# adaLN block: windowed distance attention with top-k selection and routed experts

A Trainium2 kernel in raw Bass, and a series of changes to it. Each change is traced through the code, then its result is given.

The kernel handles 8 batches of 1024 tokens as 64 chunks of 128, after a prelude that loads the weights, forms the modulation and projects the queries into `qT_all`. Each engine runs the same `steps` loop, in which one step works on several chunks at different pipeline stages. The tensor engine builds masked distances in the four `psD` banks, first with `masks` (`start=True`) and then with `distances` (`start=False`). The scalar and vector engines turn these into `key`, thresholds, `infl` and weights, and later stages form attention, a second normalisation and the expert product. Buffers are reused by chunk index, and counting semaphores order every access across engines as well as dependent instructions on the scalar, vector and gpsimd engines.

## The inputs

The reference program's inputs, by name, type and shape:

~~~text
L0_attn_x: float32 [8, 1024, 128]
L0_attn_enc_q: float32 [8, 128, 16]
L0_attn_enc_v: float32 [8, 128, 16]
L0_attn_metric_w1: float32 [128, 64]
L0_attn_metric_b1: float32 [64]
L0_attn_metric_w2: float32 [64, 128]
L0_attn_metric_b2: float32 [128]
L0_attn_base_metric: float32 [8, 16]
L0_attn_hebb_U: float32 [8, 16, 4]
L0_attn_hebb_V: float32 [8, 4, 16]
L0_attn_decoder: float32 [128, 128]
L0_ffn_Wr: float32 [8, 128]
L0_ffn_A: float32 [8, 64, 128]
L0_ffn_Bw: float32 [8, 128, 64]
L0_c: float32 [8, 128]
L0_wmod: float32 [128, 768]
~~~

## The kernel

This version passes the check below. Parts that the changes do not touch are left out, as marked.

~~~python
from contextlib import ExitStack
import struct
import numpy as np
import concourse.bass as bass
from concourse import mybir
ALU = mybir.AluOpType
ACT = mybir.ActivationFunctionType
F32 = mybir.dt.float32
BF16 = mybir.dt.bfloat16
AX_X = mybir.AxisListType.X
P = 128
NB, T, D = 8, 1024, 128
NH, HD = 8, 16
WIN, TOPK = 64, 32
RANK = 4
NE, ER = 8, 64
NR, NG = 4, 2
TP = T + WIN
CH = P
NCH = NB * T // CH
CPB = T // CH
HALF = 512
VD = HD + 1
HW = WIN // 2
QH0 = WIN
QW = 2 * HD
B0 = WIN + QW
PW = B0 + WIN
SW = 3 * B0
NBLK = T // WIN + 1
VP = 2 * VD
NT = 17
BIG = 1e30
GONE = -3e38
KEEP = -16.0
EPS_LN = 1e-5
GATE2 = 0.2 * 0.2
C_ID = 0
C_MASK = C_ID + P
C_OWN = C_MASK + PW + 2
C_ROW = C_OWN + 2 * CH
C_SELN = C_ROW + 3
C_SELQ = C_SELN + NG * NH
C_SELE = C_SELQ + NR * HD
C_BLK = C_SELE + HD
C_EXP = C_BLK + NG * NR
C_END = C_EXP + NE * ER
# ... lines 48 to 80 left out
def counting():
    jp, j = np.arange(WIN)[:, None], np.arange(WIN)[None, :]
    eye, after = (jp == j).astype(np.float32), (jp >= j).astype(np.float32)
    below, equal = 97.0 * eye - 1.0, 33.0 * eye - after
    m = np.zeros((P, 2, P), np.float32)
    for a in range(2):
        rows = slice(a * WIN, (a + 1) * WIN)
        m[rows, 0, rows] = 0.5 * (equal - below)
        m[rows, 1, rows] = -0.5 * equal
    return m
def adaln_block(nc, x, encq, encv, w1, b1, w2, b2, base, hebu, hebv, dec, wr, amat, bmat, cin, wmod, consts, counts, out):
    ctx = ExitStack()
    def sb(name, shape, dt=F32):
        return ctx.enter_context(nc.sbuf_tensor(name, shape, dt))
    def sem(name):
        return ctx.enter_context(nc.semaphore(name))
    with ctx:
# ... lines 98 to 197 left out
        psD = ctx.enter_context(nc.psum_tensor("psD", [P, 4, 512], F32))
        psW = ctx.enter_context(nc.psum_tensor("psW", [P, 2, 512], F32))
        psC = ctx.enter_context(nc.psum_tensor("psC", [P, 512], F32))
        psX = ctx.enter_context(nc.psum_tensor("psX", [P, 512], F32))
# ... lines 202 to 321 left out
        def need(eng, s, value):
            if value > 0:
                eng.wait_ge(s, value)
        ROWS_IN = 16 * (NR + NG + NG)
        FIRST, LAST = -3, NCH + 3
        def steps(step, routing=None):
            for i in range(FIRST, LAST + 1):
                if routing and i <= 1:
                    routing(i)
                step(i)
        def there(k):
            return 0 <= k < NCH
        def gates_with(k):
            return k // CPB if k % CPB == 1 else None
        def expert_with(k):
            return k // CPB if k % CPB == 3 else None
        def column(k):
            return k * CH + (k // CPB) * WIN
        def new_blocks(k):
            c = k % CPB
            return [2 * c + n for n in range(3) if n or c == 0]
        block = ctx.enter_context(nc.Block())
        @block.sync
        def _(sync):
# ... lines 346 to 354 left out
            for dst, src in ((encv_sb, encv), (w1_sb, w1), (b1_sb, b1), (w2_sb, w2), (b2_sb, b2), (base_sb, base),
                             (hebu_sb, hebu), (hebv_sb, hebv), (dec_sb, dec), (wr_sb, wr), (a_sb, amat), (b_sb, bmat)):
                sync.dma_start(dst[:], src).then_inc(wts_in, 16)
            sync.dma_start(count_f.rearrange("p (m j) -> p m j", m=2), counts).then_inc(count_in, 16)
            sync.dma_start(x0_sb[:], x.rearrange("(b t) d -> b t d", b=NB)[:, 0, :]).then_inc(wts_in, 16)
            for n0 in range(4, 2 * NB, 4):
                for u in range(4):
# ... lines 362 to 365 left out
            def step(i):
                k = i + 3
                if there(k):
                    s, c0 = k % 2, column(k)
                    need(sync, dist_ready, k - 1)
                    for r in range(NR):
                        rows = slice(32 * r, 32 * r + HD + 1)
                        sync.dma_start(tst[rows, s], qT_all[rows, :, c0 + WIN:c0 + WIN + CH]).then_inc(rows_in[s], 16)
                    sync.wait_ge(nst_ready, k + 1)
                    sync.wait_ge(s_ready, k + 1)
                    for g in range(NG):
# ... lines 377 to 393 left out
            for s in range(2):
                sync.wait_ge(out_in[s], 16 * NCH // 2)
        @block.gpsimd
        def _(pool):
            links = [0]
            def link(ins):
                links[0] += 1
                ins.then_inc(pool_chain, 1)
                pool.wait_ge(pool_chain, links[0])
# ... lines 403 to 415 left out
            nc.gpsimd.tensor_copy(windows[:, :, :, 0:HD], con[:, C_SELE:C_SELE + HD].unsqueeze(1).unsqueeze(1)
                                  .broadcast_to([P, 2 * NG, 2, HD])).then_inc(ones_set, 1)
            nc.gpsimd.tensor_copy(ident_bf[:], ident).then_inc(bf_set, 1)
            nc.gpsimd.tensor_copy(mask_bf[:], con[:, C_MASK:C_MASK + PW + 2]).then_inc(bf_set, 1)
            pool.wait_ge(count_in, 16)
            nc.gpsimd.tensor_copy(count_bf[:].rearrange("p m j -> p (m j)"), count_f).then_inc(bf_set, 1)
            pool.wait_ge(wts_in, 16 * 13)
            pool.wait_ge(ones_set, 1)
            hk = NH * RANK
# ... lines 425 to 447 left out
            def step(i):
# ... lines 449 to 475 left out
                if there(i - 2) and i % 4 == 2:
                    four = (i - 2) // 4
                    pool.wait_ge(n2_ready, 4 * four + 4)
                    need(pool, hsc_ready, four)
                    nc.gpsimd.tensor_scalar(gat[:], n2[:, four % 2], GATE2, 0.1, ALU.is_gt, ALU.mult).then_inc(gat_ready, 1)
# ... lines 481 to 510 left out
                if there(k):
                    blk = 2 * (k % CPB)
                    pool.wait_ge(vst_ready, 2 * k + 2)
                    need(pool, c_ready, k - 1)
                    nc.gpsimd.tensor_tensor(vdif[:, k % 2], vst[:, blk + 1:blk + 3], vst[:, blk:blk + 2],
# ... lines 516 to 522 left out
        def _(act):
            act.preload_act_table_set("natural_log_exp_and_others")
            act.wait_ge(c_in, 32)
            nc.scalar.activation(ec[:], c_sb[:], ACT.Exp, scale=-1.0).then_inc(ec_ready, 1)
            act.wait_ge(bias_set, 7)
            def logvar(n, u):
                act.wait_ge(mv_ready, 4 * n + 4)
                nc.scalar.activation(rs_p[:, u], mv_p[:, u, :, 1], ACT.Ln, bias=bias[:, 0:1]).then_inc(lnv_p, 1)
            def invstd(n, u):
                act.wait_ge(lnv_p, n + 1)
                nc.scalar.activation(rs_p[:, u], rs_p[:, u], ACT.Exp, scale=-0.5).then_inc(rs_ready, 1)
            for n in range(2):
                logvar(n, n)
                invstd(n, n)
            act.wait_ge(pmod_ready, 1)
            nc.scalar.activation(modT[:].rearrange("p j b -> p (j b)"), psC[:, 0:6 * NB], ACT.Copy).then_inc(modT_ready, 1)
            act.wait_ge(pmod_ready, 2)
            for j in range(2):
                nc.scalar.activation(modn[:, j * 384:(j + 1) * 384], psW[0:NB, j, 0:384], ACT.Copy).then_inc(modn_ready, 1)
            act.wait_ge(modT_ready, 2)
            act.wait_ge(con_in, 16)
            def columns(n):
                return bass.ds((n // 2) * TP + WIN + (n % 2) * HALF, HALF)
            def to_hT(n, u):
                b = n // 2
                act.wait_ge(pT_ready, n + 1)
                nc.scalar.activation(hT_all[:, columns(n)], psW[:, u % 2], ACT.Identity, bias=modT[:, 0, bass.ds(b, 1)],
                                     scale=modT[:, 1, bass.ds(b, 1)]).then_inc(hT_ready, 1)
            def to_q(n, u):
                for g in range(NG):
                    act.wait_ge(pq_ready, 2 * n + g + 1)
                    nc.scalar.activation(qT_all[:, g, columns(n)], psD[:, 2 * (u % 2) + g], ACT.Relu,
                                         bias=con[:, C_ROW + 2:C_ROW + 3],
                                         accum_out=qsum[:, g, u % 2, bass.ds(n // 2, 1)]).then_inc(q_ready, 1)
            to_hT(0, 0)
            act.wait_ge(pheb_ready, 2)
            for g in range(NG):
                nc.scalar.activation(selheb[:, g, 1], psX[:, 256 + g * 64:320 + g * 64], ACT.Copy).then_inc(selheb_ready, 1)
            for s in range(2):
                windows = sst[:, s].rearrange("p g (n x) -> p g n x", n=3)[:, :, 0:2, QH0:B0]
                heb = psX[:, 384:384 + NG * HD].rearrange("p (g e) -> p g e", g=NG)
                nc.scalar.activation(windows[:, :, :, HD:QW], heb.unsqueeze(2).broadcast_to([P, NG, 2, HD]),
                                     ACT.Copy).then_inc(selheb_ready, 1)
            logvar(2, 2)
            invstd(2, 2)
# ... lines 568 to 583 left out
            act.wait_ge(p0_ready, 1)
            nc.scalar.activation(z8[:, 0:2].rearrange("p a b -> p (a b)"), psW[0:NB, 1, 0:256], ACT.Copy).then_inc(r0_act, 1)
            nc.scalar.activation(z8[:, 2], psW[0:NB, 1, 256:384], ACT.Relu).then_inc(r0_act, 1)
            act.preload_act_table_set("natural_log_exp_and_others")
            act.wait_ge(z_ready, 1)
            nc.scalar.activation(sp[:, 1], sp[:, 0], ACT.Abs).then_inc(sp_act, 1)
            act.wait_ge(sp_act, 1)
            nc.scalar.activation(sp[:, 2], sp[:, 1], ACT.Exp, scale=-1.0).then_inc(sp_act, 1)
            act.wait_ge(r0_dve, 1)
            nc.scalar.activation(s8[:, 2], s8[:, 1], ACT.Ln).then_inc(r0_act, 1)
            act.wait_ge(r0_act, 3)
            nc.scalar.activation(s8[:, 3], s8[:, 2], ACT.Exp, scale=-0.5).then_inc(r0_act, 1)
            act.wait_ge(sp_dve, 1)
            nc.scalar.activation(sp[:, 4], sp[:, 3], ACT.Ln).then_inc(sp_act, 1)
            def routing(i):
                if i == -2:
                    act.wait_ge(r0_dve, 4)
                    nc.scalar.activation(s8[:, 7, 0:1], s8[:, 6, 1:2], ACT.Ln, bias=bias[0:NB, 0:1]).then_inc(r0_act, 1)
                    act.wait_ge(r0_act, 5)
                    nc.scalar.activation(s8[:, 7, 1:2], s8[:, 7, 0:1], ACT.Exp, scale=-0.5).then_inc(r0_act, 1)
                    act.wait_ge(r0_dve, 7)
                    nc.scalar.activation(s8[:, 11], s8[:, 8], ACT.Exp, bias=s8[:, 10, 0:1]).then_inc(r0_act, 1)
            def step(i):
                k = i - 4
                if there(k):
                    s = k % 2
                    act.wait_ge(mvc_ready, k + 1)
                    need(act, nc_ready, k - 1)
                    need(act, rs_done, k)
                    nc.scalar.activation(lv_c[:], mv_c[:, s, 1:2], ACT.Ln, bias=bias[:, 0:1]).then_inc(lnc_done, 1)
                    nc.scalar.activation(nm_c[:, s:s + 1], mv_c[:, s, 0:1], ACT.Copy, scale=-1.0).then_inc(nm_done, 1)
                    act.wait_ge(lnc_done, k + 1)
                    nc.scalar.activation(rs_c[:, s:s + 1], lv_c[:], ACT.Exp, scale=-0.5).then_inc(rs_done, 1)
                if there(i - 2) and i % 4 == 2:
                    four = (i - 2) // 4
                    act.wait_ge(n2_ready, 4 * four + 4)
                    need(act, rnn_ready, four)
                    nc.scalar.activation(lnn[:], n2[:, four % 2], ACT.Ln, bias=bias[:, 6:7]).then_inc(lnn_done, 1)
                    act.wait_ge(lnn_done, four + 1)
                    need(act, hsc_ready, four)
                    nc.scalar.activation(rnn[:], lnn[:], ACT.Exp, scale=-0.5).then_inc(rnn_ready, 1)
                k = i + 1
                if there(k):
                    act.wait_ge(dist_ready, k + 1)
                    need(act, pair_done, 2 * k)
                    need(act, osp_ready, k - 3)
                    nc.scalar.activation(qh[:, k % 4], pQH, ACT.Copy).then_inc(qhs_ready, 1)
                    need(act, diff_ready, k - 1)
                    need(act, xT_ready, k - 1)
                    nc.scalar.activation(key[:, k % 2].rearrange("p (h j) -> p h j", h=NH), pA, ACT.Relu).then_inc(outer_ready, 1)
                k = i - 2
                if there(k):
# ... lines 636 to 638 left out
                    for v in range(2):
                        rows = slice(v * WIN, (v + 1) * WIN)
                        nc.scalar.activation(cst[rows, k % 2].rearrange("p (r a) e -> p r (a e)", r=4), pc[rows, :, v],
                                             ACT.Copy).then_inc(cst_ready, 1)
                k = i - 1
                if there(k):
# ... lines 645 to 647 left out
                    nc.scalar.activation(fst[:, 1], pDT, ACT.Sign, bias=bias[:, 5:6]).then_inc(f_ready, 1)
                need(act, pnn_ready, min(i + 3, NCH))
                need(act, pn_ready, min(i + 4, NCH))
                k = i - 1
                if there(k):
# ... lines 653 to 657 left out
                    for a in range(2):
                        rows = slice(a * WIN, (a + 1) * WIN)
                        nc.scalar.activation(vst[rows, blocks[0]:blocks[0] + m, :, a * VD:a * VD + HD], pv[rows],
                                             ACT.Relu).then_inc(vst_ready, 1)
                k = i + 3
                if there(k):
                    s = k % 2
                    need(act, rows_in[s], ROWS_IN * (k // 2))
                    nc.scalar.activation(nst[:, s], pN, ACT.Copy).then_inc(nst_ready, 1)
                k = i + 2
                if there(k):
                    need(act, gat_ready, k // 4 - 1)
                    need(act, rnn_ready, k // 4 - 1)
                    nc.scalar.activation(n2[:, k // 4 % 2, k % 4 * NH:(k % 4 + 1) * NH], pNN, ACT.Copy,
                                         scale=-2.0).then_inc(n2_ready, 1)
                k = i - 4
                if there(k):
                    b = k // CPB
                    act.wait_ge(pn2_ready, k + 1)
                    act.wait_ge(att_ready, min(k + 2, NCH))
                    need(act, y_ready, k - 1)
                    nc.scalar.activation(h2T[:, k % 2], pN2, ACT.Identity, bias=modT[:, 3, b:b + 1],
                                         scale=modT[:, 4, b:b + 1]).then_inc(h2T_ready, 1)
                k = i - 3
                if there(k):
                    act.wait_ge(att_ready, k + 1)
                    need(act, y_ready, k - 1)
                    nc.scalar.activation(x2[:, k % 2], pAtt, ACT.Copy).then_inc(x2_ready, 1)
                k = i + 1
                if there(k):
                    act.wait_ge(d2_ready, k + 1)
                    if k:
                        act.wait_ge(dist_ready, min(k + 2, NCH))
                    need(act, pair_done, 2 * k)
                    high = key[:, k % 2].rearrange("p (h u j) -> p h u j", h=NH, u=2)[:, :, 1]
                    nc.scalar.activation(pHi, high, ACT.Copy, scale=-1.0).then_inc(hi_ready, 1)
                    e = infl[:, k % 2]
                    if k == 0:
                        act.wait_ge(r0_pe, 3)
                    act.wait_ge(xT_ready, k + 1)
                    need(act, w_ready, k - 1)
                    nc.scalar.activation(e, pXT, ACT.Ln, bias=bias[:, 1:2]).then_inc(ln_done, 1)
                    act.wait_ge(ln_done, k + 1)
                    nc.scalar.activation(e, e, ACT.Exp, scale=0.5).then_inc(root_done, 1)
                if there(i):
                    act.wait_ge(picked, 6 * i + 6)
                    need(act, w_ready, i)
                    if i == 0:
                        act.wait_ge(top_set, 2)
                    nc.scalar.activation(pHigh, top[:, 1].rearrange("p h n -> p (h n)"), ACT.Copy,
                                         scale=-1.0).then_inc(high_done, 1)
                k = i - 4
                if there(k):
                    act.wait_ge(y_ready, k + 1)
                    need(act, po_ready, min(k + 3, NCH))
                    need(act, out_in[k % 2], 16 * (k // 2))
                    nc.scalar.activation(yo[:, k % 2], pY, ACT.Copy).then_inc(yo_ready, 1)
                k = i - 2
                if there(k):
                    act.wait_ge(po_ready, k + 1)
                    need(act, att_ready, k - 1)
                    nc.scalar.activation(oT[:, k % 2], pO, ACT.Copy).then_inc(oT_ready, 1)
                k = i + 1
                if there(k):
                    e = infl[:, k % 2]
                    act.wait_ge(root_done, k + 1)
                    nc.scalar.activation(e, e, ACT.Exp, scale=-1.0).then_inc(infl_ready, 1)
            steps(step, routing)
        @block.vector
        def _(dve):
            links = [0]
            def link(ins):
                links[0] += 1
                ins.then_inc(dve_chain, 1)
                dve.wait_ge(dve_chain, links[0])
            v = nc.vector
            def stats(n, u):
                dve.wait_ge(xp_in[u], 16 * (n // 4) + 16)
                for c in range(4):
                    v.bn_stats(st_p[:, u, c], xp[:, u, c]).then_inc(st_ready, 1)
                for c in range(4):
                    dve.wait_ge(st_ready, 4 * n + c + 1)
                    v.bn_aggr(mv_p[:, u, c], st_p[:, u, c]).then_inc(mv_ready, 1)
            def normalise(n, u):
                dve.wait_ge(rs_ready, n + 1)
                need(dve, pT_ready, n - 1)
                for c in range(4):
                    last = v.tensor_scalar(xn[:, u % 2, c], xp[:, u, c], mv_p[:, u, c, 0:1],
                                           rs_p[:, u, c:c + 1], ALU.subtract, ALU.mult)
                last.then_inc(xn_ready, 1)
            def every_8th(b):
                dve.wait_ge(q_ready, 4 * b + 4)
                v.tensor_reduce(qsum8[:, :, bass.ds(b, 1)], qT_all[:, :, bass.ds(b * TP + WIN, T // 8, step=8)],
                                AX_X, ALU.add).then_inc(qsum8_ready, 1)
# ... lines 752 to 764 left out
            stats(3, 3)
            dve.wait_ge(modn_ready, 2)
            gview = modn.rearrange("b (u v d) -> b u v d", u=2, v=3)[:, :, 2]
            link(v.tensor_scalar(gsgn, gview, 0.0, 2.0, ALU.is_ge, ALU.mult))
# ... lines 769 to 774 left out
            for g in range(NG):
                v.tensor_copy(selheb[:, g, 0], con[:, C_SELQ:C_SELQ + NR * HD]).then_inc(selheb_ready, 1)
            for n in range(2, 4):
                stats(n + 2, (n + 2) % 4)
# ... lines 779 to 795 left out
            v.scalar_tensor_tensor(out=sig[:], in0=qsum8[:], scalar=0.5 * 8 / T, in1=sig[:], op0=ALU.mult,
                                   op1=ALU.add).then_inc(sig_ready, 1)
            dve.wait_ge(wts_in, 16 * 13)
            dve.wait_ge(pm2_ready, 1)
            z = sp[:, 0].rearrange("p (g b) -> p g b", g=NG)
# ... lines 801 to 846 left out
            def routing(i):
                if i == -1:
                    dve.wait_ge(r0_pe, 4)
                    lg = s8[:, 8]
                    link(v.tensor_copy(lg, psX[0:NB, 144:144 + NE]))
                    link(v.max(s8[:, 9], lg))
                    v.tensor_scalar(s8[:, 10, 0:1], s8[:, 9, 0:1], -1.0, None, ALU.mult).then_inc(r0_dve, 1)
                    link(v.tensor_scalar(s8[:, 12], lg, s8[:, 9, 1:2], None, ALU.is_gt))
                    link(v.tensor_scalar(s8[:, 13], lg, s8[:, 9, 1:2], None, ALU.is_equal))
                    link(v.tensor_copy(s8[:, 14], s8[:, 13]))
                    for sh in (1, 2, 4):
                        link(v.tensor_copy(s8[:, 15], s8[:, 14]))
                        link(v.tensor_tensor(s8[:, 14, sh:NE], s8[:, 14, sh:NE], s8[:, 15, 0:NE - sh], ALU.add))
                    link(v.tensor_reduce(s8[:, 16, 0:1], s8[:, 12], AX_X, ALU.add))
                    link(v.tensor_scalar(s8[:, 16, 1:2], s8[:, 16, 0:1], -1.0, 2.0, ALU.mult, ALU.add))
                    link(v.tensor_scalar(s8[:, 17], s8[:, 14], s8[:, 16, 1:2], None, ALU.is_le))
                    link(v.tensor_tensor(s8[:, 17], s8[:, 17], s8[:, 13], ALU.mult))
                    link(v.tensor_tensor(s8[:, 17], s8[:, 17], s8[:, 12], ALU.add))
                    dve.wait_ge(r0_act, 7)
                    link(v.tensor_tensor(s8[:, 18], s8[:, 11], s8[:, 17], ALU.mult))
                    link(v.tensor_reduce(s8[:, 19, 0:1], s8[:, 18], AX_X, ALU.add))
                    link(v.reciprocal(s8[:, 19, 1:2], s8[:, 19, 0:1]))
                    v.tensor_scalar(s8[:, 20], s8[:, 18], s8[:, 19, 1:2], None, ALU.mult).then_inc(r0_dve, 1)
            def gates(b):
                halves = "p (g x) -> p g x"
                v.tensor_tensor(dec_b[:, b].rearrange(halves, g=NG), dec_sb[:].rearrange(halves, g=NG), pGate[0],
                                ALU.mult).then_inc(gatew_ready, 1)
                v.tensor_copy(g_b[:, b].rearrange(halves, g=NG), pGate[1]).then_inc(gatew_ready, 1)
            def expert(b):
                g = g_b[:, b].rearrange("p (g x) -> p g x", g=NG)
                dve.wait_ge(gatew_ready, 2 * b + 2)
                v.tensor_tensor(g, g, pGate[2], ALU.mult).then_inc(gb_ready, 1)
            def pick(rnd, u):
                where = slice(8 * rnd + 1, 8 * rnd + 9)
                for h in range(NH):
                    last = v.max(top[:, u, h, where], low_high[:, u, h])
                last.then_inc(picked, 1)
            def drop(u):
                for h in range(NH):
                    last = v.match_replace(low_high[:, u, h], top[:, u, h, 1:9], low_high[:, u, h], GONE)
                last.then_inc(picked, 1)
            def spread_gates():
                dve.wait_ge(r0_pe, 6)
                v.tensor_copy(gate_er[:].rearrange("p k b -> p (k b)"), psX[:, 160:160 + 4 * NB]).then_inc(r0_dve, 1)
            def pairs(k):
                lo = key[:, k % 2].rearrange("p (h u j) -> p h u j", h=NH, u=2)[:, :, 0]
                dve.wait_ge(hi_ready, k + 1)
                need(dve, picked, 6 * k - 1)
                v.scalar_tensor_tensor(out=low_high[:, 0], in0=pHi, scalar=-1.0, in1=lo, op0=ALU.mult,
                                       op1=ALU.min).then_inc(pair_done, 1)
                need(dve, picked, 6 * k)
                v.scalar_tensor_tensor(out=low_high[:, 1], in0=lo, scalar=-1.0, in1=pHi, op0=ALU.mult,
                                       op1=ALU.min).then_inc(pair_done, 1)
            def step(i):
                if there(i):
                    dve.wait_ge(pair_done, 2 * i + 1)
                    need(dve, theta_ready, i)
                    pick(0, 0)
                    dve.wait_ge(pair_done, 2 * i + 2)
                    pick(0, 1)
                    dve.wait_ge(picked, 6 * i + 1)
                    drop(0)
                k = i + 1
                if there(k):
# ... lines 911 to 915 left out
                    e = key[:, k % 2].rearrange("p (h j) -> p h j", h=NH)
                    v.scalar_tensor_tensor(out=e, in0=pB, scalar=0.0, in1=e, op0=ALU.max, op1=ALU.min).then_inc(d2_ready, 1)
                k = i - 2
                if there(k):
# ... lines 920 to 953 left out
                if there(i):
                    dve.wait_ge(high_done, i + 1)
                    need(dve, diff_ready, i - 1)
                    v.tensor_tensor_scan(meet[:, i % 2].rearrange("p h n -> p (h n)"), pHigh,
                                         top[:, 0].rearrange("p h n -> p (h n)"), BIG, ALU.min, ALU.max).then_inc(theta_ready, 1)
            steps(step, routing)
        @block.tensor
        def _(pe):
            mm = nc.tensor.matmul
            pe.wait_ge(sil_ready, 1)
            for j in range(6):
                last = mm(psC[:, j * NB:(j + 1) * NB], wmod_sb[:, j * D:(j + 1) * D], sil[:], start=True, stop=True)
            last.then_inc(pmod_ready, 1)
            for j in range(2):
                last = mm(psW[0:NB, j, 0:384], sil[:], wmod_sb[:, j * 384:(j + 1) * 384], start=True, stop=True)
            last.then_inc(pmod_ready, 1)
            pe.wait_ge(con_in, 16)
            pe.wait_ge(wq_in, 16)
            pe.wait_ge(modn_ready, 2)
            def to_pT(n, u):
                pe.wait_ge(xn_ready, n + 1)
                need(pe, hT_ready, n - 1)
                for c in range(4):
                    last = nc.tensor.transpose(psW[:, u % 2, c * P:(c + 1) * P], xn[:, u % 2, c], ident)
                last.then_inc(pT_ready, 1)
            def to_pq(n, u):
                pe.wait_ge(hT_ready, n + 1)
                for g in range(NG):
                    mm(psD[:, 2 * (u % 2) + g], encq_sb[:, g],
                       hT_all[:, bass.ds((n // 2) * TP + WIN + (n % 2) * HALF, HALF)],
                       start=True, stop=True).then_inc(pq_ready, 1)
            to_pT(0, 0)
            to_pT(1, 1)
            pe.wait_ge(diag_ready, 2 * NG)
            for g in range(NG):
                mm(psX[:, 384 + g * HD:384 + (g + 1) * HD], udiag[:, g].rearrange("k r e -> k (r e)"), hebv_sb[:],
                   start=True, stop=True)
                mm(psX[:, 256 + g * 64:320 + g * 64], udiag[:, g].rearrange("k r e -> k (r e)"),
                   vdiag[:, g].rearrange("k r e -> k (r e)"), start=True, stop=True).then_inc(pheb_ready, 1)
            to_pq(0, 0)
            for n0 in range(1, 2 * NB - 4, 4):
                for u in range(4):
                    to_pT(n0 + u + 1, u)
                    to_pq(n0 + u, u + 1)
            for n in range(2 * NB - 3, 2 * NB):
                if n + 1 < 2 * NB:
                    to_pT(n + 1, n + 1)
                to_pq(n, n)
            def keep_clock(bank, width, times):
                for _ in range(times):
                    mm(bank[0:1, 0:NG * width].rearrange("p (g x) -> p g x", g=NG), ident_bf[:, 0:1],
                       mask_bf[:, 0:width].unsqueeze(1).broadcast_to([P, NG, width]), start=True, stop=True)
            pe.wait_ge(bf_set, 3)
            pe.wait_ge(modT_ready, 1)
            keep_clock(psC, PW, 14)
            pe.wait_ge(wts_in, 16 * 13)
            pe.wait_ge(sig_ready, 1)
            pe.wait_ge(selheb_ready, 2 * NG + 2)
            for g in range(NG):
                last = mm(psX[0:64, 0:NB], w1_sb[:, g], sig[:, g], start=(g == 0), stop=(g == NG - 1))
            last.then_inc(pm1_ready, 1)
            pe.wait_ge(q_ready, 4 * NB)
            first = slice(WIN, NB * TP, TP)
            for g in range(NG):
                o = psW[0:NB, 1, 0:256].rearrange("p (a r g e) -> p a r g e", a=2, r=NR, g=NG)[:, :, :, g]
                mm(o, qT_all[:, g, first], selheb[:, g].rearrange("p a (r e) -> p a r e", r=NR), start=True, stop=True)
            mm(psW[0:NB, 1, 256:384], hT_all[:, first], encv_sb[:], start=True, stop=True).then_inc(p0_ready, 1)
            pe.wait_ge(h1_ready, 1)
            for g in range(NG):
                last = mm(psX[:, 64 + g * NB:64 + (g + 1) * NB], w2_sb[:, g], h1[:], start=True, stop=True)
            last.then_inc(pm2_ready, 1)
# ... lines 1025 to 1027 left out
            def routing_front():
                pe.wait_ge(z_ready, 1)
                pe.wait_ge(r0_dve, 2)
                nc.tensor.transpose(psX[:, 128:128 + NB], z8[:, 6], con[0:NB, 0:NB]).then_inc(r0_pe, 1)
                pe.wait_ge(r0_dve, 3)
                mm(psX[0:NB, 256:384], o0T[:], dec_sb[:], start=True, stop=True).then_inc(r0_pe, 1)
            def routing_logits():
                pe.wait_ge(r0_dve, 5)
                nc.tensor.transpose(psX[:, 136:136 + NB], z8[:, 8], con[0:NB, 0:NB]).then_inc(r0_pe, 1)
                pe.wait_ge(r0_dve, 6)
                mm(psX[0:NB, 144:144 + NE], h0T[:], wr_sb[:], start=True, stop=True).then_inc(r0_pe, 1)
            def routing_turn():
                pe.wait_ge(r0_dve, 8)
                nc.tensor.transpose(psX[0:NE, 152:152 + NB], s8[:, 20], con[0:NB, 0:NB]).then_inc(r0_pe, 1)
            def routing_spread():
                pe.wait_ge(r0_dve, 9)
                for kt in range(4):
                    last = mm(psX[:, 160 + kt * NB:160 + (kt + 1) * NB], con[0:NE, C_EXP + kt * P:C_EXP + (kt + 1) * P],
                              gateT[:], start=True, stop=True)
                last.then_inc(r0_pe, 1)
            encv_a = encv_sb[:].rearrange("p (r a e) -> p a r e", r=4, a=2)
            def bank_of(r):
                return psD[:, r].rearrange("p (g x) -> p g x", g=NG)
            def masks(r):
                mm(bank_of(r)[:, :, 0:PW], ident_bf[:], mask_bf[:, 0:PW].unsqueeze(1).broadcast_to([P, NG, PW]), start=True,
                   stop=False, skip_group_check=True)
            def distances(s):
                for g in range(NG):
                    for r in range(NR):
                        strip = slice(32 * r, 32 * r + HD + 2)
                        for late in range(2):
                            toks = slice(late * WIN, (late + 1) * WIN)
                            last = mm(bank_of(r)[toks, g, 0:PW], tst[strip, s, g, toks], sst[strip, s, g, late * B0:late * B0 + PW],
                                      start=False, stop=(g == NG - 1), skip_group_check=True)
                return last
            def gate_rows(b):
                for u in range(2):
                    last = mm(pGate[u], con[0:NB, b:b + 1].broadcast_to([NB, P]), gn[:, u].rearrange("b (g x) -> b g x", g=NG),
                              start=False, stop=True, skip_group_check=True)
                return last
            def expert_sum(b):
                pe.wait_ge(bsc_ready, b + 1)
                for kt in range(4):
                    mm(pGate[2], a_sb[:, kt], bsc[:, kt].rearrange("p (g x) -> p g x", g=NG), start=False, stop=False,
                       skip_group_check=True)
                return mm(pGate[2], ident, ident.rearrange("p (g x) -> p g x", g=NG), start=False, stop=True,
                          skip_group_check=True)
            def drained(times):
                if times:
                    pe.wait_ge(pair_done, 2 * NCH)
                    keep_clock(psD[:, 0], PW, times)
            def step(i):
                k = i - 2
                if there(k):
                    blk = 2 * (k % CPB)
                    pe.wait_ge(vst_ready, 2 * k + 2)
                    need(pe, cst_ready, 2 * k)
                    keep_clock(psC, PW, {NCH: 0, NCH + 1: 9}.get(i, 2))
                    def context(part, values, first):
                        for r in range(4):
                            o = pC[:, r * 2 * VP:(r + 1) * 2 * VP].rearrange("p (v x) -> p v x", v=2)
                            done = mm(o, wab[:, k % 2, part, r * P:(r + 1) * P], values[:, :, r], start=first and r == 0,
                                      stop=not first, skip_group_check=True)
                        return done
# ... lines 1092 to 1103 left out
                if there(k):
                    pe.wait_ge(diff_ready, k + 1)
                    need(pe, w_ready, k)
                    for r in range(4):
                        last = nc.tensor.transpose(pDT[:, r * P:(r + 1) * P], diff[:, r * P:(r + 1) * P], ident)
                    last.then_inc(dT_ready, 1)
                need(pe, ln_done, min(i + 1, NCH))
                k = i - 1
                if there(k):
# ... lines 1113 to 1121 left out
                if there(k):
                    need(pe, n2_ready, k - 1)
                    pe.wait_ge(opnd_ready, k + 1)
                    for g in range(NG):
# ... lines 1126 to 1128 left out
                if there(k):
                    pe.wait_ge(nst_ready, k + 1)
                    mm(pNN, nst[:, k % 2, WIN:3 * WIN], con[0:2 * NH, C_ID + NH:C_ID + 2 * NH], start=True,
                       stop=True).then_inc(pnn_ready, 1)
                if i == -3:
                    routing_front()
                    keep_clock(psC, PW, 6)
                    routing_logits()
                if i == -2:
                    keep_clock(psC, PW, 8)
                if i == -1:
                    routing_turn()
                    keep_clock(psC, PW, 8)
                if i == 0:
                    keep_clock(psC, PW, 12)
                drained({NCH - 1: 3, NCH: 3}.get(i, 0))
                k = i - 1
                if there(k):
                    pe.wait_ge(f_ready, 2 * k + 2)
                    mm(pZ, count_bf[:, 0], fst[:, 0], start=True, stop=False)
                    mm(pZ, count_bf[:, 1], fst[:, 1], start=False, stop=True).then_inc(count_ready, 1)
                drained({NCH + 2: 2, NCH + 3: 6}.get(i, 0))
                k = i - 4
                if there(k):
                    pe.wait_ge(nc_ready, k + 1)
                    need(pe, oT_ready, min(k + 2, NCH))
                    need(pe, yo_ready, k)
                    keep_clock(psX, PW, {NCH - 3: 3, NCH - 2: 4, NCH - 1: 3}.get(i, 0))
                    nc.tensor.transpose(pN2, n_c[:, k % 2], ident).then_inc(pn2_ready, 1)
                k = i - 3
                if there(k):
                    pe.wait_ge(xs_in[k % 4], 16 * (k // 4) + 16)
                    pe.wait_ge(oT_ready, k + 1)
                    need(pe, yo_ready, k - 1)
                    pe.wait_ge(gatew_ready, 2 * (k // CPB) + 1)
                    mm(pAtt, ident, xs[:, k % 4], start=True, stop=False)
                    mm(pAtt, oT[:, k % 2], dec_b[:, k // CPB], start=False, stop=True).then_inc(att_ready, 1)
                k = i + 2
                if there(k):
                    pe.wait_ge(rows_in[k % 2], ROWS_IN * (k // 2) + ROWS_IN)
                    need(pe, d2_ready, k)
                    if k == 1:
                        pe.wait_ge(pair_done, 2)
                    for r in range(NR):
                        masks(r)
                    last = distances(k % 2)
                    if gates_with(k) is not None:
                        last = gate_rows(gates_with(k))
                    if expert_with(k) is not None:
                        last = expert_sum(expert_with(k))
                    last.then_inc(dist_ready, 1)
                k = i + 1
                if there(k):
                    pe.wait_ge(d2_ready, k + 1)
                    need(pe, vst_ready, 2 * (k - 1))
                    pe.wait_ge(nst_ready, min(k + 3, NCH))
                    pe.wait_ge(n2_ready, min(k + 2, NCH))
                    for r in range(4):
                        last = nc.tensor.transpose(pXT[:, r * P:(r + 1) * P], key[:, k % 2, r * P:(r + 1) * P], ident)
                    last.then_inc(xT_ready, 1)
                if i == -1:
                    routing_spread()
                drained({NCH + 2: 3, NCH + 3: 2}.get(i, 0))
                k = i - 4
                if there(k):
                    pe.wait_ge(h2T_ready, k + 1)
                    need(pe, x2_ready, min(k + 2, NCH))
                    pe.wait_ge(gb_ready, k // CPB + 1)
                    mm(pY, ident, x2[:, k % 2], start=True, stop=False)
                    mm(pY, h2T[:, k % 2], g_b[:, k // CPB], start=False, stop=True).then_inc(y_ready, 1)
                k = i - 2
                if there(k):
                    need(pe, x2_ready, k)
                    need(pe, h2T_ready, k - 1)
                    keep_clock(psX[:, 2 * P:4 * P], P, {NCH - 2: 6, NCH - 1: 5, NCH: 3, NCH + 1: 7}.get(i, 0))
                    pe.wait_ge(osp_ready, k + 1)
                    nc.tensor.transpose(pO, osp[:, k % 2], ident).then_inc(po_ready, 1)
            steps(step)
def kernel(**inputs):
# ... lines 1208 to 1210 left out
    def padded(w):
        w = w.reshape(w.shape[:-1] + (NR, NG, HD))
        w = np.moveaxis(w, -2, -3)
        w = np.pad(w, [(0, 0)] * (w.ndim - 1) + [(0, 32 - HD)])
        return w.reshape(w.shape[:-3] + (NG, P))
# ... lines 1216 to 1238 left out
    args = [nc.dram_tensor(k, v.shape, F32, kind="ExternalInput").ap() for k, v in arrays.items()]
    args.append(nc.dram_tensor("out_0", (NB * T, D), F32, kind="ExternalOutput").ap())
# ... lines 1241 to 1244 left out
~~~

## The check

Each version is built for the chip and then run in the instruction-level simulator with its race detector on. The run must end, and the outputs must be finite and agree with the reference within bounds. A version can fail by a data race (a PSUM bank conflict among them), a semaphore race, a deadlock, NaN or inf, wrong values, a read of memory that it has not written, or a refusal by the build. The simulator fills memory that was never written with NaN and refuses most reads of bytes that still belong to an earlier tile.

## Change 1, to the kernel above

~~~diff
--- before.py
+++ after.py
@@ -991,6 +991,7 @@
                 mm(psX[:, 256 + g * 64:320 + g * 64], udiag[:, g].rearrange("k r e -> k (r e)"),
                    vdiag[:, g].rearrange("k r e -> k (r e)"), start=True, stop=True).then_inc(pheb_ready, 1)
             to_pq(0, 0)
+            pe.wait_ge(modn_ready, 2)
             for n0 in range(1, 2 * NB - 4, 4):
                 for u in range(4):
                     to_pT(n0 + u + 1, u)
@@ -1006,7 +1007,7 @@
             pe.wait_ge(bf_set, 3)
             pe.wait_ge(modT_ready, 1)
             keep_clock(psC, PW, 14)
-            pe.wait_ge(wts_in, 16 * 13)
+            pe.wait_ge(wts_in, 16 * 11)
             pe.wait_ge(sig_ready, 1)
             pe.wait_ge(selheb_ready, 2 * NG + 2)
             for g in range(NG):
@@ -1072,6 +1073,14 @@
                        skip_group_check=True)
                 return mm(pGate[2], ident, ident.rearrange("p (g x) -> p g x", g=NG), start=False, stop=True,
                           skip_group_check=True)
+            def turned(k):
+                pe.wait_ge(d2_ready, k + 1)
+                need(pe, vst_ready, 2 * (k - 1))
+                pe.wait_ge(nst_ready, min(k + 3, NCH))
+                pe.wait_ge(n2_ready, min(k + 2, NCH))
+                for r in range(4):
+                    last = nc.tensor.transpose(pXT[:, r * P:(r + 1) * P], key[:, k % 2, r * P:(r + 1) * P], ident)
+                last.then_inc(xT_ready, 1)
             def drained(times):
                 if times:
                     pe.wait_ge(pair_done, 2 * NCH)
~~~

The change adds a second `modn_ready` wait on the tensor engine before the `to_pT` loop, lowers the `wts_in` wait before the `w1_sb` matmuls from `16 * 13` to `16 * 11`, and defines a function `turned`. Two things are to be checked: whether the added `modn_ready` wait is met without later tensor-engine work, and whether `w1_sb` and `w2_sb` have landed before the matmuls read them.

`pe.wait_ge(modn_ready, 2)` already stands ahead of `to_pT(0, 0)`. Its two increments come from the scalar engine's two copies of `psW`, which wait for `pmod_ready` at 2, and both `pmod_ready` increments sit on matmuls issued earlier still. The added line asks for the count that the tensor engine has already passed, so it needs no later work.

The sync engine counts 13 printed loads on `wts_in`, with `w1_sb` second, `w2_sb` fourth and `hebv_sb` eighth. They bring 208, so a wait for 176 ends. Earlier on the tensor engine, directly behind `pe.wait_ge(diag_ready, 2 * NG)`, a matmul reads `hebv_sb[:]`, and the kernel above is free of races there, so the waits up to that matmul carry that load's arrival.

The Trainium skill's page "DMA: Bandwidth & Descriptors" says that only the full count proves that loads sharing a semaphore have landed. That count includes `w1_sb`, `w2_sb` and every other load on `wts_in`, and the gpsimd engine's printed wait asks for it in full with `pool.wait_ge(wts_in, 16 * 13)`. The function `turned` is never called.

Verdict: it passes the check.

Result: the version passed the check.

## Change 2, to the kernel above

~~~diff
--- before.py
+++ after.py
@@ -697,8 +697,6 @@
                     act.wait_ge(xT_ready, k + 1)
                     need(act, w_ready, k - 1)
                     nc.scalar.activation(e, pXT, ACT.Ln, bias=bias[:, 1:2]).then_inc(ln_done, 1)
-                    act.wait_ge(ln_done, k + 1)
-                    nc.scalar.activation(e, e, ACT.Exp, scale=0.5).then_inc(root_done, 1)
                 if there(i):
                     act.wait_ge(picked, 6 * i + 6)
                     need(act, w_ready, i)
@@ -706,6 +704,11 @@
                         act.wait_ge(top_set, 2)
                     nc.scalar.activation(pHigh, top[:, 1].rearrange("p h n -> p (h n)"), ACT.Copy,
                                          scale=-1.0).then_inc(high_done, 1)
+                k = i + 1
+                if there(k):
+                    e = infl[:, k % 2]
+                    act.wait_ge(ln_done, k + 1)
+                    nc.scalar.activation(e, e, ACT.Exp, scale=0.5).then_inc(root_done, 1)
                 k = i - 4
                 if there(k):
                     act.wait_ge(y_ready, k + 1)
@@ -1141,6 +1144,13 @@
                     keep_clock(psC, PW, 8)
                 if i == 0:
                     keep_clock(psC, PW, 12)
+                k = i + 2
+                if there(k):
+                    need(pe, d2_ready, k)
+                    if k == 1:
+                        pe.wait_ge(pair_done, 2)
+                    for r in range(NR):
+                        masks(r)
                 drained({NCH - 1: 3, NCH: 3}.get(i, 0))
                 k = i - 1
                 if there(k):
~~~

The change moves the `scale=0.5` Exp on `infl` behind the `pHigh` copy and adds an earlier `masks` pass for chunk `i + 2`, keeping the later pass. Two things are to be checked: whether each Exp on `infl` still follows the one it depends on through `ln_done` and `root_done`, and whether the earlier `d2_ready` and `pair_done` waits can be met and cover every earlier use of `psD`.

For chunk `k = i + 1` the scalar engine issues the Ln with `ln_done`, then the `pHigh` copy, then waits for `ln_done` at `k + 1` and issues the only `scale=0.5` Exp. The `scale=-1.0` Exp still waits for `root_done` at `k + 1`. Each semaphore rises once per chunk, so each count names that chunk's own write.

The early pass in step `i` needs `d2_ready` at `i + 2`. That vector instruction reads `pB` and the `key` of chunk `i + 1`. The scalar engine writes `key` from `pA` behind `dist_ready` `i + 2`, `xT_ready` `i` and `pair_done` `2i + 2`. The tensor engine supplied those distances in step `i - 1` and those transposes in step `i - 2`. The scalar engine also waits there for `diff_ready` `i` and `osp_ready` `i - 2`, counts that the tensor engine has by then waited for itself, ahead of its `pDT` and `pO` transposes.

The count therefore covers `pQH`, `pA`, `pB` and, through `pair_done`, `pHi` up to chunk `i`. The next `pHi` waits for `dist_ready` `i + 3`, which is this chunk's own. Only chunk 0 lacks that wait, and `pe.wait_ge(pair_done, 2)` at `k == 1` covers it. The very first pass has no `d2_ready` wait, but `pe.wait_ge(q_ready, 4 * NB)` in the prelude already puts it behind the last `to_q` read of `psD`. The later pass has `start=True` and overwrites the mask.

Verdict: it passes the check.

Result: the version passed the check.

## Change 3, on top of change 2

~~~diff
--- before.py
+++ after.py
@@ -1176,11 +1176,6 @@
                 k = i + 2
                 if there(k):
                     pe.wait_ge(rows_in[k % 2], ROWS_IN * (k // 2) + ROWS_IN)
-                    need(pe, d2_ready, k)
-                    if k == 1:
-                        pe.wait_ge(pair_done, 2)
-                    for r in range(NR):
-                        masks(r)
                     last = distances(k % 2)
                     if gates_with(k) is not None:
                         last = gate_rows(gates_with(k))
~~~

The change deletes the `masks` pass and its two waits that stand directly before `distances`, so that the pass placed earlier in the same step is the only one. Two things are to be checked: whether the `psD` banks keep their masks and written bits from that pass until `distances` accumulates, and whether the `d2_ready` and `pair_done` waits of that pass order `distances` behind the previous chunk's readers.

Each early `masks(r)` has `start=True` and writes columns `0:PW` of both halves of bank `r`, leaving their bits set. In the same step the matmuls before `distances` go to `pZ`, `pN2` and `pAtt`, apart from the `keep_clock` ones into the separate tensor `psX` in step `NCH - 3`. In the kernel above these three are issued ahead of the `d2_ready` wait that protects chunk `i + 1`'s readers of `psD`, so in a kernel free of bank conflicts they lie elsewhere. `drained` does write `psD[:, 0]`, but from step `NCH - 1` on, where `i + 2` is at least 65 and `there(k)` is false. Mask and bits stand when `distances` adds with `start=False`.

The early pass holds `need(pe, d2_ready, k)` and the `pair_done` wait with the same `k = i + 2`. Later tensor instructions inherit both, and the Trainium skill's TensorE page says that matmuls start and complete in program order. New readers of `pA` and `pQH` wait for `dist_ready` `k + 1`, and so does the `pHi` write of chunk `k - 1`, so they follow `distances`. Chunk 0's `pHi` write lacks that wait, but `pair_done` at 2 shows it finished before chunk 1's early pass. The order of `distances` behind the previous chunk therefore holds.

Verdict: it passes the check.

Result: the version passed the check.

## Change 4, to the kernel above

~~~diff
--- before.py
+++ after.py
@@ -1166,11 +1166,6 @@
                 k = i + 2
                 if there(k):
                     pe.wait_ge(rows_in[k % 2], ROWS_IN * (k // 2) + ROWS_IN)
-                    need(pe, d2_ready, k)
-                    if k == 1:
-                        pe.wait_ge(pair_done, 2)
-                    for r in range(NR):
-                        masks(r)
                     last = distances(k % 2)
                     if gates_with(k) is not None:
                         last = gate_rows(gates_with(k))
~~~

The change deletes, ahead of `distances`, the `d2_ready` and `pair_done` waits and the loop that calls `masks`. Two things are to be checked: whether the tensor engine writes `psD` for a chunk only after the previous chunk's readers have finished, and whether the `start=False` matmuls in `distances` find the mask in each `psD` bank with its written bits set for this chunk alone.

In tensor step -1, `distances` for chunk 1 now stands behind `pe.wait_ge(rows_in[k % 2], ROWS_IN * (k // 2) + ROWS_IN)`, which is `rows_in[1]` at 128. The `tst` loads from `qT_all` counted there come first, the other loads follow `nst_ready` and `s_ready` at 2, and the scalar engine makes chunk 1's `nst` copy in its step -2. It reads chunk 0's `pA` into `key` in step -1, behind `dist_ready` 1 and after that copy. The row count therefore says nothing about this read. The deleted `need(pe, d2_ready, k)` asked for 1, a count reached only after `key` and `pB` had been used.

The tensor engine can thus write `psD` banks while the scalar engine reads chunk 0 from them. The Trainium skill's PSUM page calls this a collision within a bank and quadrant, reads included.

The matmuls in `distances` all carry `start=False`. `to_pq` left the bits set over all 512 columns, so chunk 0 adds its distances to old query sums without a mask, and chunk 1 adds to chunk 0. Those wrong values are compared after the run, so the race at chunk 1 is met first.

Verdict: it fails with a data race.

Result: the version failed with a data race.

~~~text
PsumBankConflict: PSUM bank conflict (core 0): PE WRITE(psD) and the earlier Activation READ(psD) both use PSUM bank 0, partitions 0-31, and nothing orders them: the earlier instruction is Activation instruction #104 and engine PE is only synchronized with Activation instructions through #102. Two engines may not access one 2048-byte PSUM bank within the same 32-partition quadrant at the same time, reads included and whether or not their bytes overlap (here partitions 0-127 on Activation and 0-63 on PE): the bank is one single-ported RAM per partition and the hardware does not arbitrate. On trn2 the NEFF runs to completion and NRT reports TRAINIUM_NC_ERROR_TYPE_PSUM_COLLISION (NRT_EXEC_COMPLETED_WITH_ERR, code 1004), a colliding read can return corrupted data and a colliding Activation or DVE write is mostly dropped; measured for every pairing of a PE write, an Activation read or write and a DVE read or write in one block, clean across quadrants and across banks. Order the two with a semaphore wait, or put them on different banks. (neuron-cc's scheduler fences such pairs, in a pass concourse does not run; Tile serializes the accesses to each PSUM bank.)
[cut]
~~~

## Change 5, on top of change 2

~~~diff
--- before.py
+++ after.py
@@ -697,6 +697,8 @@
                     act.wait_ge(xT_ready, k + 1)
                     need(act, w_ready, k - 1)
                     nc.scalar.activation(e, pXT, ACT.Ln, bias=bias[:, 1:2]).then_inc(ln_done, 1)
+                    act.wait_ge(ln_done, k + 1)
+                    nc.scalar.activation(e, e, ACT.Exp, scale=0.5).then_inc(root_done, 1)
                 if there(i):
                     act.wait_ge(picked, 6 * i + 6)
                     need(act, w_ready, i)
@@ -704,11 +706,6 @@
                         act.wait_ge(top_set, 2)
                     nc.scalar.activation(pHigh, top[:, 1].rearrange("p h n -> p (h n)"), ACT.Copy,
                                          scale=-1.0).then_inc(high_done, 1)
-                k = i + 1
-                if there(k):
-                    e = infl[:, k % 2]
-                    act.wait_ge(ln_done, k + 1)
-                    nc.scalar.activation(e, e, ACT.Exp, scale=0.5).then_inc(root_done, 1)
                 k = i - 4
                 if there(k):
                     act.wait_ge(y_ready, k + 1)
~~~

The change moves the `scale=0.5` Exp on `infl` from behind the `pHigh` copy back to directly behind the Ln, and leaves both `masks` passes in place. Two things are to be checked: whether each chunk has one such Exp and one `root_done` increment before the `scale=-1.0` Exp, and whether the two `masks` passes leave the mask exactly once in `psD` when `distances` accumulates.

For chunk `k = i + 1` the scalar engine issues the Ln with `ln_done`, waits for `ln_done` at `k + 1`, and issues the `scale=0.5` Exp with `root_done`. The block behind the `pHigh` copy is gone, so each chunk has one such Exp and one increment. The closing Exp waits for `root_done` at `k + 1`, which is this chunk's root. The moved instruction waits only for the Ln directly ahead of it, so its earlier place adds no dependence on another engine.

Both `masks` passes use `k = i + 2` and cover the four banks through `range(NR)`. Each matmul has `start=True`, which by the Trainium skill's PSUM page clears the bank's bits in the written quadrants and then overwrites the addressed elements. The second pass therefore replaces the first pass's values in columns `0:PW` and adds nothing to them. Its bits are set when `distances` follows with `start=False`, and matmuls complete in program order on this engine. The sum holds the mask once, plus this chunk's distances.

Verdict: it passes the check.

Result: the version passed the check.
